# Graph network forward pass with masked attention and per-edge message layers

A Trainium2 kernel in raw Bass, and a series of changes to it. Each change is traced through the code, then its result is given.

Pool scatters edge counts into the dense matrix `c_flat`, and the attention layers walk it in NB = 25 blocks of 128 rows. In the first layer Scalar makes a mask of 1e30 where the count is 0, Vector takes the masked row maximum and floors it with `lowest`, Scalar and Vector form the score in `stile`, Scalar takes its exponential into `ptile`, and Vector bounds that at 1.0 and multiplies by the counts. Tensor then sums `lw` times `ptile` over the blocks in PSUM. Two passes over the edges, `p1` and `p2`, follow, and the last two layers repeat the dense attention with four score tiles in `stile4`. The semaphores `scored`, `arg_ready`, `exp_ready`, `p_ready` and `pv_done` count blocks across engines, `Steps` counts Vector's own instructions, and `barrier` separates the phases.

## The inputs

The reference program's inputs, by name, type and shape:

~~~text
x: float32 [3125, 64]
src: int32 [103125]
dst: int32 [103125]
edge_attr_64: float32 [103125, 64]
edge_attr_8: float32 [103125, 8]
edge_weight: float32 [103125]
L0_gnn_W: float32 [64, 64]
L0_gnn_a: float32 [1, 128]
L0_gnn_ln_gamma: float32 [64]
L0_gnn_ln_beta: float32 [64]
L1_gnn_Wk1: float32 [64, 64]
L1_gnn_Wk2: float32 [64, 64]
L1_gnn_Wk3: float32 [64, 576]
L1_gnn_Wv1: float32 [64, 64]
L1_gnn_Wv2: float32 [64, 64]
L1_gnn_Wv3: float32 [64, 576]
L1_gnn_W_logit: float32 [128, 4]
L1_gnn_W_out: float32 [576, 64]
L2_gnn_W: float32 [64, 64]
L2_gnn_a_src: float32 [64]
L2_gnn_a_dst: float32 [64]
L2_gnn_b: float32 [64]
L3_gnn_attn_w: float32 [128]
~~~

## The kernel

This version passes the check below. Parts that the changes do not touch are left out, as marked.

~~~python
from contextlib import ExitStack, contextmanager
import concourse.bass as bass
from concourse import mybir
P = 128
N, D, E = 3125, 64, 103125
NB = -(-N // P)
NP = NB * P
W = 808
K = 4
T = W // K
TW = K * P
S = 8
PAD_SRC, PAD_DST = NP, NP - 1
KG = 8
G, GW = W // KG, KG * P
COLS = 512
NJ = -(-N // COLS)
CROW = 3126
CSIZE = P * NB * CROW
DUMP = NP * N + 1
BEFORE = 2048.0
BIG = 1.0e30
EPS = 1e-5
HEADS = ((0, 10), (10, 28), (28, 46), (46, 64))
ORDER = (0, 2, 1, 3)
HROWS = NP + P
C_ID, C_DUMP, C_SEL, C_NID = 0, P, P + KG, P + KG + 4 * P
C_ALL = C_NID + NB
class Steps:
    def __init__(self, eng, sem):
        self.eng, self.sem, self.n, self.var = eng, sem, 0, None
    def ran(self, ins):
        ins.then_inc(self.sem, 1)
        self.n += 1
    def settle(self):
        if self.var is None:
            if self.n:
                self.eng.wait_ge(self.sem, self.n)
        else:
            self.eng.wait_ge(self.sem, self.var + self.n)
    def do(self, ins):
        self.ran(ins)
        self.settle()
    @contextmanager
    def loop(self, trips, steps):
        n = self.n
        with self.eng.Fori(0, trips) as i:
            self.var = i * steps
            yield i
            assert self.n - n == steps, (self.n - n, steps)
        self.var, self.n = None, n + trips * steps
def build(nc, x_in, src_in, dst_in, dst_before, dst_after, ea64, ea8, ew, w0, a0, gam, bet, wk1, wk2, wk3, wv1, wv2, wv3,
          wlog, wout, w2, a2s, a2d, b2, aw3, const, pair_weights, out):
    F32, BF16, I32 = mybir.dt.float32, mybir.dt.bfloat16, mybir.dt.int32
    ALU, ACT, AX = mybir.AluOpType, mybir.ActivationFunctionType, mybir.AxisListType.X
    c_flat = nc.dram_tensor("c_flat", (CSIZE, 1), F32).ap()
    c_zero_v = c_flat.rearrange("(p b f) o -> p b (f o)", p=P, b=NB)
    c_rows = c_flat[0:NP * N, :].rearrange("(b p f) o -> b p (f o)", b=NB, p=P)
    mask_rows = nc.dram_tensor("mask_rows", (NB, P, N), BF16).ap()
    pair_rows = nc.dram_tensor("pair_rows", (G, GW), F32).ap()
    h_table = nc.dram_tensor("h_table", (HROWS, D), F32).ap()
    xs_dump = nc.dram_tensor("xs_dump", (P, W * D), F32).ap()
    hs_dump = nc.dram_tensor("hs_dump", (T, 3 * D, TW), BF16).ap()
    run_rows = nc.dram_tensor("run_rows", (P * W, D), F32).ap()
    run_v = run_rows.rearrange("(p c) f -> p (c f)", p=P)
    ea64_v = ea64.rearrange("p c f -> p (c f)")
    with ExitStack() as ctx:
        def sb(name, shape, dt=F32):
            return ctx.enter_context(nc.sbuf_tensor(name, shape, dt))
        def sem(name):
            return ctx.enter_context(nc.semaphore(name))
# ... lines 72 to 90 left out
        proj = sb("proj", [P, NB, D + 2])
        main = sb("main", [D, 3, D + 2])
        vrep = sb("vrep", [D, 3, P])
        stat = sb("stat", [P, 4, NB])
        gamb = sb("gamb", [P, D])
        betb = sb("betb", [P, D])
        b2b = sb("b2b", [P, D])
        wtmp = sb("wtmp", [D, 3, D])
        vtmp = sb("vtmp", [D, 2, 2])
        ARENA = 34624
        arena = sb("arena", [P, ARENA])
        firstc = sb("firstc", [P, 2])
        lowest = sb("lowest", [P, 1])
        cnt, cnt_in, row_f = (sb(n, [P, NB])[:, :] for n in ("cnt", "cnt_in", "row_f"))
        class Carve:
            def __init__(self):
                self.at = 0
            def __call__(self, cols, dt=F32):
                words = cols if dt in (F32, I32) else -(-cols // 2)
                assert self.at + words <= ARENA, (self.at, words)
                v = arena[:, self.at:self.at + words]
                self.at += words
                return v if dt == F32 else v.bitcast(dt)
        cv = Carve()
        brow = cv(NP)
        ctile = [cv(N) for _ in range(2)]
        stile = [cv(N) for _ in range(2)]
        ptile = [cv(N) for _ in range(2)]
        mask = [cv(N, BF16)[:, 0:N] for _ in range(2)]
        spare = cv(N)
# ... lines 121 to 165 left out
        def stage():
            c = Carve()
            c.at = stage_at
            return c
# ... lines 170 to 216 left out
        ps = [ctx.enter_context(nc.psum_tensor(f"ps{i}", [P, COLS], F32)) for i in range(8)]
# ... lines 218 to 226 left out
        row_counted = sem("row_counted")
        rows_ready = sem("rows_ready")
        ln_var, ln_std, h_ready = sem("ln_var"), sem("ln_std"), sem("h_ready")
        ht_ps, ht_sb = sem("ht_ps"), sem("ht_sb")
        proj_ps, proj_sb, brow_ps, brow_sb = sem("proj_ps"), sem("proj_sb"), sem("brow_ps"), sem("brow_sb")
        c_in = [sem(f"c_in{i}") for i in range(2)]
        c4_in = [sem(f"c4_in{i}") for i in range(4)]
        mask_in = [sem(f"mask_in{i}") for i in range(4)]
        mask_out = [sem(f"mask_out{i}") for i in range(2)]
        row_maxed, bias_ready, scored = sem("row_maxed"), sem("bias_ready"), sem("scored")
        sp_go = sem("sp_go")
        masked, maxed = sem("masked"), sem("maxed")
        arg_ready, exp_ready, p_ready, pv_done = (
            sem("arg_ready"), sem("exp_ready"), sem("p_ready"), sem("pv_done"))
        mt_ps, mt_sb, diag_sb, mrow_ps, mrow_sb = (
            sem("mt_ps"), sem("mt_sb"), sem("diag_sb"), sem("mrow_ps"), sem("mrow_sb"))
        ot_sb, agg_ps = sem("ot_sb"), sem("agg_ps")
        act_q, act_a = sem("act_q"), sem("act_a")
        table_out = sem("table_out")
        ea_in = [sem(f"ea_in{i}") for i in range(2)]
        gathered = [sem(f"gathered{i}") for i in range(2)]
        xs_out = [sem(f"xs_out{i}") for i in range(2)]
        hs_out = [sem(f"hs_out{i}") for i in range(2)]
        tr_ps, eat_sb, u_ready, ut_ps, ut_sb = (
            sem("tr_ps"), sem("eat_sb"), sem("u_ready"), sem("ut_ps"), sem("ut_sb"))
        idx_ready = sem("idx_ready")
# ... lines 253 to 271 left out
        def barrier(eng, k):
            eng.drain().then_inc(phase, 1)
            eng.wait_ge(phase, 5 * k)
        def at(sem_, value, eng):
            if not (isinstance(value, int) and value <= 0):
                eng.wait_ge(sem_, value)
        def fence(eng, go):
            eng.sem_inc(go, 1)
        block = ctx.enter_context(nc.Block())
        def by_four(loop, first, last, body):
            n = (last - first) // 4
            with loop(n) as i:
                for j in range(first, first + 4):
                    body(i * 4 + j, j % 4, i + j // 4, i * 2 + j // 2)
            for b in range(first + 4 * n, last):
                body(b, b % 4, b // 4, b // 2)
        @block.sync
        def _(sp):
# ... lines 290 to 315 left out
            sp.wait_ge(pairs_out, 16)
            def load_group(g, par, turn):
                if turn is not None:
                    sp.wait_ge(group_ready, turn)
                sp.dma_start(fb[par], pair_rows[bass.ds(g, 1), :].to_broadcast([P, GW])).then_inc(fb_in[par], 16)
            load_group(0, 0, None)
            load_group(1, 1, None)
# ... lines 323 to 326 left out
            barrier(sp, 1)
            def load_pass(rows, tiles, arrived, used, base):
                n = len(tiles)
                def one(b, r, quarter=None, half=None):
                    if not (isinstance(b, int) and b < n):
                        sp.wait_ge(used, b + (base + 1 - n))
                        if not isinstance(b, int):
                            fence(sp, sp_go)
                    sp.dma_start(tiles[r % n], rows[bass.ds(b, 1), :, :].rearrange("o p f -> (o p) f")).then_inc(arrived[r % n], 16)
                for b in range(n):
                    one(b, b)
                by_four(lambda m: sp.Fori(0, m), n, NB, one)
            def load4(b, r):
                sp.dma_start(ctile4[r % 4], c_rows[bass.ds(b, 1), :, :].rearrange("o p f -> (o p) f")).then_inc(c4_in[r % 4], 16)
            def store_mask(b, r):
                sp.wait_ge(masked, b + 1)
                if not isinstance(b, int):
                    fence(sp, sp_go)
                sp.dma_start(mask_rows[bass.ds(b, 1), :, :].rearrange("o p f -> (o p) f"), mask[r % 2]).then_inc(mask_out[r % 2], 16)
            def turn4(b, r, quarter, half):
                store_mask(b, r)
                sp.wait_ge(p_ready, b - 1)
                if not isinstance(b, int):
                    fence(sp, sp_go)
                load4(b + 2, r + 2)
# ... lines 352 to 379 left out
            for s_ in range(S):
                half = s_ % 2
                sp.dma_start(wo[s_ // 2][half * D:(half + 1) * D, :], wout_v[s_]).then_inc(wloaded, 16)
            def p1_load(t, par):
                sp.dma_start(ea[par], ea64_v[:, bass.ds(t * (K * D), K * D)]).then_inc(ea_in[par], 16)
            def p1_stores(t, par, xs_n, h2_n):
                if xs_n is not None:
                    sp.wait_ge(gathered[par], xs_n)
                    sp.dma_start(xs_dump[:, bass.ds(t * (K * D), K * D)], xs[par]).then_inc(xs_out[par], 16)
                if h2_n is not None:
                    sp.wait_ge(hs_ready, t)
                    sp.dma_start(hs_dump[bass.ds(t - 1, 1), :, :].rearrange("o (k d) n -> (o d) k n", k=3), hs[1 - par][0:D, :, :]).then_inc(hs_out[1 - par], 16)
            full = 2 * K * 16
            p1_load(0, 0)
# ... lines 394 to 416 left out
            def p2_rows(t, par):
                sp.dma_start(xs2[par], xs_dump[:, bass.ds(t * (K * D), K * D)]).then_inc(tile_in[par], 16)
            def p2_hidden(t, par):
                for k in range(2):
                    sp.dma_start(hv[par][k], hs_dump[bass.ds(t, 1), k * D:k * D + P, :].rearrange("o p f -> (o p) f")).then_inc(hidden_in[par], 16)
            def p2_store(t, par):
                sp.wait_ge(run_sb, t + 1)
                sp.dma_start(run_v[:, bass.ds(t * (K * D), K * D)], run[par]).then_inc(run_out[par], 16)
            def p2_turn(t, par, store=True, rows=True):
                sp.wait_ge(y_ps, t * 5 - 5)
                p2_hidden(t, par)
                if store:
                    p2_store(t - 3, 1 - par)
                if rows:
                    sp.wait_ge(xa_sb, t)
                    p2_rows(t + 1, 1 - par)
# ... lines 433 to 459 left out
        def _(pool):
            pool.wait_ge(rows_ready, 1)
            for b in range(NB):
                if b >= 4:
                    pool.wait_ge(row_counted, b - 3)
                pool.indirect_dma_start(out=found[b % 4], out_offset=None, in_=dst_in,
                                        in_offset=bass.IndirectOffsetOnAxis(ap=row_i[:, b:b + 1], axis=0)).then_inc(row_found[b % 4], 16)
            pool.wait_ge(c_zeroed, 16 * NB)
            def scatter(g, par):
                pool.wait_ge(group_ready, g + 1)
                if not isinstance(g, int):
                    fence(pool, pool_go)
                for k in range(KG):
                    pool.indirect_dma_start(out=c_flat, out_offset=bass.IndirectOffsetOnAxis(ap=cidx[par][:, k:k + 1], axis=0),
                                            in_=count[par][:, k:k + 1], in_offset=None,
                                            compute_op=ALU.add, oob_is_err=True).then_inc(scattered, 16)
                pool.wait_ge(scattered, (g + 1) * (16 * KG))
            with pool.Fori(0, (G - 1) // 2) as i:
                scatter(i * 2, 0)
                scatter(i * 2 + 1, 1)
            scatter(G - 1, 0)
            barrier(pool, 1)
            barrier(pool, 2)
            barrier(pool, 3)
            for v in (w1[0], w1[1], w2kk, w2v, k3[4], wo[4], wo[5], sht[0], sht[1]):
                z = pool.memset(v, 0.0)
            z.then_inc(setup_p, 1)
            def p1_gather(t, par, n):
                if n is not None:
                    pool.wait_ge(xs_out[par], n * 16)
                    pool.wait_ge(u_ready, t - 1)
                pool.wait_ge(idx_ready, t + 1)
                if not isinstance(t, int):
                    fence(pool, pool_go)
                for k in range(2 * K):
                    to = (xs, xd)[k // K][par]
                    pool.indirect_dma_start(out=to[:, (k % K) * D:(k % K + 1) * D], out_offset=None, in_=h_table,
                                            in_offset=bass.IndirectOffsetOnAxis(ap=gidx[par][:, k:k + 1], axis=0)).then_inc(gathered[par], 16)
            p1_gather(0, 0, None)
            p1_gather(1, 1, None)
# ... lines 500 to 522 left out
            p2_xa(1, 1, 16)
            with pool.Fori(0, (T - 2) // 2) as i:
                for r in range(2):
                    p2_xa(i * 2 + (2 + r), r, i * 16 + 32)
            barrier(pool, 7)
            pool.wait_ge(chain_d, 14)
            pool.indirect_dma_start(out=run_rows, out_offset=bass.IndirectOffsetOnAxis(ap=first_end[:, 0:1], axis=0),
                                    in_=carryc[:, :], in_offset=None, compute_op=ALU.add, oob_is_err=True).then_inc(carry_out, 16)
            pool.wait_ge(carry_out, 16)
            for b in range(NB):
                pool.indirect_dma_start(out=got[:, b, :], out_offset=None, in_=run_rows,
                                        in_offset=bass.IndirectOffsetOnAxis(ap=end_i[:, b:b + 1], axis=0)).then_inc(sums_in, 16)
            barrier(pool, 8)
            for k in range(2):
                barrier(pool, 9 + k)
        @block.tensor
        def _(pe):
            pe.wait_ge(consts, 32)
            pe.wait_ge(setup_d, 4)
            pe.matmul(ps[0][:, 0:P], ones[:, :], diag0, start=True, stop=True).then_inc(setup_a, 1)
            pe.wait_ge(wloaded, 16 * 11)
            for k in range(2):
                last = pe.transpose(ps[1 + k][0:D, 0:D], wtmp[:, k, :], ident[0:D, 0:D])
            last.then_inc(setup_a, 1)
            pe.wait_ge(setup_d, 5)
            pe.matmul(ps[3][0:D, 0:2], wtmp[:, 0, :], vtmp[:, 0, :], start=True, stop=True)
            pe.matmul(ps[4][0:D, 0:2], wtmp[:, 2, :], vtmp[:, 1, :], start=True, stop=True).then_inc(setup_a, 1)
            pe.wait_ge(setup_d, 6)
            def node_stage(k, layer):
# ... lines 552 to 562 left out
                for j in range(NJ):
# ... lines 564 to 566 left out
                    pe.matmul(ps[(4 + j) % 8][:, 0:n], vrep[:, k, :], ht[:, j * COLS:j * COLS + n], start=True, stop=True).then_inc(brow_ps, 1)
            def sums(base, rows):
                def body(b, par, i):
                    pe.wait_ge(p_ready, b + (base + 1))
                    if not isinstance(b, int):
                        fence(pe, pe_go)
                    for j in range(NJ):
                        n = min(COLS, N - j * COLS)
                        last = pe.matmul(ps[j][0:rows, 0:n], lw[par][:, 0:rows], ptile[par][:, j * COLS:j * COLS + n],
                                         start=isinstance(b, int) and b == 0, stop=isinstance(b, int) and b == NB - 1)
                    last.then_inc(pv_done, 1)
                body(0, 0, 0)
                with pe.Fori(0, (NB - 3) // 2) as i:
# ... lines 580 to 583 left out
            def back(k, rows):
                pe.wait_ge(ot_sb, NJ * (k + 1))
                pe.wait_ge(ot_clear, k + 1)
                for b in range(NB):
                    last = pe.transpose(ps[b // 7][:, (b % 7) * rows:(b % 7 + 1) * rows], ot[0:rows, b * P:(b + 1) * P], ident[0:rows, 0:rows])
                    if b % 7 == 6 or b == NB - 1:
                        last.then_inc(agg_ps, 1)
# ... lines 591 to 597 left out
            def p1(t, par, front, heavy, late, n):
                q = 1 - par
                wait = lambda s_, v: at(s_, v, pe)
                def guard():
                    if not isinstance(t, int):
                        fence(pe, pe_go)
                def tb(j):
                    wait(bt_sb, (t - 1) * 4 + j - 1)
                    if j == 0:
                        wait(ut_sb, t * 2)
                    guard()
                    pe.matmul(ps[5 + j % 2][:, :], sel[:, j, :], sht[q], start=True, stop=True).then_inc(tb_ps, 1)
                def kmm(j):
                    wait(bt_sb, (t - 1) * 4 + j + 1)
                    guard()
                    last = pe.matmul(ps[7][D:P, :], k3[j], bt[j], start=j == 0, stop=j == 3)
                    if j == 3:
                        last.then_inc(yk_ps, 1)
# ... lines 616 to 618 left out
                if late:
                    wait(prod_sb, t - 1)
                    wait(lg_sb, t - 2)
                    wait(eat_sb, min(t, T) if isinstance(t, int) else t)
                    guard()
                    for c in range(K):
# ... lines 625 to 685 left out
            barrier(pe, 4)
            def flip(n, out_rows, src, cols):
                pe.wait_ge(chain_d, n)
                pe.transpose(out_rows, src, ident[0:cols, 0:cols]).then_inc(chain_p, 1)
            flip(1, ps[0][0:4, 0:P], repl[:, 0:4], P)
            flip(2, ps[1][0:4, 0:P], repl[:, 4:8], P)
# ... lines 692 to 697 left out
            def p2(t, par, front, heavy, late, n=None):
                q = 1 - par
                wait = lambda s_, v: at(s_, v, pe)
                def guard():
                    if not isinstance(t, int):
                        fence(pe, pe_go)
                def tb(j):
                    wait(dt_sb, (t - 1) * 4 + j - 1)
                    guard()
                    pe.matmul(ps[3 + j % 2][:, :], sel[:, j, :], sht2[q], start=True, stop=True).then_inc(tv_ps, 1)
                def y(j):
                    wait(vt_sb, (t - 1) * 5 + j - 1)
                    guard()
                    bank = ps[5 + (j + q) % 2]
                    for k in range(3):
                        if j < 4:
                            last = pe.matmul(bank[:, :], v3[j][k], hv[q][k // 2], start=k == 0, stop=k == 2)
                        else:
                            for half in range(2):
                                last = pe.matmul(bank[half * D:(half + 1) * D, 0:TW // 2], v3[j][k][:, 0:D],
                                                 hv[q][k // 2][:, half * (TW // 2):(half + 1) * (TW // 2)], start=k == 0, stop=k == 2)
                    last.then_inc(y_ps, 1)
                def om(j):
                    if j < 4:
                        half = j % 2 * D
                        return pe.matmul(ps[7][half:half + D, :], wo[j], vt[j], start=j < 2, stop=False)
                    for k in range(2):
                        last = pe.matmul(ps[7][k * D:(k + 1) * D, k * (TW // 2):(k + 1) * (TW // 2)], wo[4 + k], vt[4], start=False, stop=True)
                    return last
# ... lines 727 to 803 left out
        def _(act):
            def deviation(n):
                act.wait_ge(ln_var, n)
                act.activation(stat[:, 3, :], stat[:, 2, :], ACT.Sqrt, bias=eps[:, :], scale=1.0 / D).then_inc(ln_std, 1)
            def node_stage(k):
                for j in range(NJ):
                    n = min(COLS, NP - j * COLS)
                    act.wait_ge(ht_ps, NJ * k + j + 1)
                    act.activation(ht[:, j * COLS:j * COLS + n], ps[j][0:D, 0:n], ACT.Copy).then_inc(ht_sb, 1)
                for j in range(NJ):
                    n = min(COLS, NP - j * COLS)
                    act.wait_ge(brow_ps, NJ * k + j + 1)
                    act.activation(brow[:, j * COLS:j * COLS + n], ps[(4 + j) % 8][:, 0:n], ACT.Copy).then_inc(brow_sb, 1)
            def evac(k, rows):
                act.wait_ge(pv_done, NB * (k + 1))
                for j in range(NJ):
                    n = min(COLS, N - j * COLS)
                    act.activation(ot[0:rows, j * COLS:j * COLS + n], ps[j][0:rows, 0:n], ACT.Copy).then_inc(ot_sb, 1)
            deviation(1)
            node_stage(0)
            barrier(act, 1)
            def l0_mask(b, r, quarter, half):
                act.wait_ge(c4_in[r], quarter * 16 + 16)
                if not (isinstance(b, int) and b < 2):
                    act.wait_ge(row_maxed, b - 1)
                    act.wait_ge(mask_out[r % 2], half * 16)
                act.activation(mask[r % 2], ctile4[r], ACT.Relu, bias=big[:, :], scale=-BIG).then_inc(masked, 1)
            def l0_score(b, r):
                act.wait_ge(bias_ready, b + 1)
                at(exp_ready, b - 1, act)
                act.activation(stile[r % 2], brow[:, 0:N], ACT.Identity, bias=mx[r][:, 0:1], scale=0.2).then_inc(scored, 1)
            def l0_exp(b, r):
                act.wait_ge(arg_ready, b + 1)
                at(pv_done, b - 1, act)
                act.activation(ptile[r % 2], stile[r % 2], ACT.Exp).then_inc(exp_ready, 1)
            def l0_turn(b, r, quarter, half):
                l0_exp(b, r)
                l0_score(b + 2, (r + 2) % 4)
                l0_mask(b + 3, (r + 3) % 4, quarter + (r + 3) // 4, half + (r % 2 + 3) // 2)
            l0_mask(0, 0, 0, 0)
            l0_mask(1, 1, 0, 0)
            l0_score(0, 0)
            l0_mask(2, 2, 0, 1)
            l0_score(1, 1)
            l0_turn(0, 0, 0, 0)
            l0_turn(1, 1, 0, 0)
            by_four(lambda n: act.Fori(0, n), 2, NB - 3, l0_turn)
            l0_exp(NB - 3, (NB - 3) % 4)
            l0_score(NB - 1, (NB - 1) % 4)
# ... lines 853 to 860 left out
            def keep_logits(t):
                at(lg_ps, t - 1, act)
                act.activation(logit[:, bass.ds((t - 2) * K, K), :], ps[0][:, 256:256 + 4 * K].rearrange("p (c h) -> p c h", h=4), ACT.Copy).then_inc(lg_sb, 1)
            def components(t, par):
                at(ut_ps, t - 1, act)
                act.activation(shcur[par][:, :, :], split[:, bass.ds(t * K, K), :], ACT.Copy).then_inc(sh_ready, 1)
            def p1(t, par, late=True, ahead=True):
                wait = lambda s_, v: at(s_, v, act)
                wait(tr_ps, t + 1)
                wait(h1_ps, t - 1)
# ... lines 871 to 907 left out
            def p2(t, par, front, late):
                wait = lambda s_, v: at(s_, v, act)
                if late:
                    wait(msg_ps, t - 1)
# ... lines 912 to 931 left out
            barrier(act, 8)
            for k, layer in enumerate((2, 3)):
                deviation(4 + k)
                node_stage(1 + k)
                for j in range(NJ):
                    n = min(COLS, NP - j * COLS)
                    act.wait_ge(mrow_ps, NJ * k + j + 1)
                    act.activation(big_m[:, j * COLS:j * COLS + n], ps[j][:, 0:n], ACT.Copy).then_inc(mrow_sb, 1)
                def score(b, r):
                    act.activation(stile4[r], big_m[:, 0:N], ACT.Identity,
                                   bias=proj[:, bass.ds(b, 1), D:D + 1].rearrange("p b f -> p (b f)")).then_inc(scored, 1)
                def exp(b, r):
                    act.wait_ge(arg_ready, b + (NB * (1 + k) + 1))
                    at(pv_done, b + (NB * (1 + k) - 1), act)
                    act.activation(ptile[r % 2], stile4[r], ACT.Exp).then_inc(exp_ready, 1)
                def turn(b, r, quarter, half):
                    exp(b, r)
                    act.wait_ge(exp_ready, b + (NB * (1 + k) + 1))
                    score(b + 4, r)
                act.wait_ge(mrow_ready, k + 1)
                for b in range(4):
                    score(b, b)
                by_four(lambda n: act.Fori(0, n), 0, NB - 4, turn)
                for b in range(NB - 4, NB):
                    exp(b, b % 4)
# ... lines 957 to 962 left out
        def _(dve):
            st = Steps(dve, dve_steps)
            do, ran, settle = st.do, st.ran, st.settle
            V = nc.vector
            def signal(s_):
                dve.drain().then_inc(s_, 1)
# ... lines 969 to 1019 left out
            def bc(v):
                return v.rearrange("p (b o) -> p b o", o=1).to_broadcast([P, NB, D])
            def norm(src, dest, n, relu=0):
                do(V.tensor_reduce(out=stat[:, 0, :], in_=src, op=ALU.add, axis=AX))
                do(V.tensor_scalar(stat[:, 1, :], stat[:, 0, :], 1.0 / D, None, ALU.mult))
                do(V.tensor_tensor(dest, src, bc(stat[:, 1, :]), ALU.subtract))
                do(V.tensor_tensor(tmp_n[:, :, :], dest, dest, ALU.mult))
                V.tensor_reduce(out=stat[:, 2, :], in_=tmp_n[:, :, :], op=ALU.add, axis=AX).then_inc(ln_var, 1)
                dve.wait_ge(ln_std, n)
                do(V.reciprocal(out=stat[:, 0, :], in_=stat[:, 3, :]))
                do(V.tensor_tensor(dest, dest, bc(stat[:, 0, :]), ALU.mult))
                if relu:
                    V.tensor_scalar(dest, dest, 0.0, None, ALU.max).then_inc(h_ready, 1)
                    dve.wait_ge(h_ready, relu)
            def node_stage(k, layer):
                norm(x[:, :, :], h[:, :, :], (1, 3, 4, 5)[layer], layer + 1)
                for g in range(4):
                    n = min(7, NB - 7 * g)
                    dve.wait_ge(proj_ps, 4 * k + g + 1)
                    V.tensor_copy(out=proj[:, 7 * g:7 * g + n, :], in_=ps[g][:, 0:n * (D + 2)].rearrange("p (b f) -> p b f", b=n)).then_inc(proj_sb, 1)
                dve.wait_ge(proj_sb, 4 * (k + 1))
                dve.wait_ge(brow_sb, NJ * (k + 1))
            node_stage(0, 0)
            for b in range(NB):
                dve.wait_ge(row_found[b % 4], 16 * (b // 4 + 1))
                ran(V.scalar_tensor_tensor(junk_w, found[b % 4], nid[:, b:b + 1], ones_w, ALU.is_le, ALU.mult, accum_out=cnt_in[:, b:b + 1]))
                settle()
                V.scalar_tensor_tensor(junk_w, found[b % 4], nid[:, b:b + 1], ones_w, ALU.is_equal, ALU.mult, accum_out=exist[:, b:b + 1]).then_inc(row_counted, 1)
                dve.wait_ge(row_counted, b + 1)
            ran(V.tensor_scalar(exist[:, :], exist[:, :], 1.0, None, ALU.min))
# ... lines 1050 to 1052 left out
            def group(g, par, n):
                dve.wait_ge(fb_in[par], n * 16)
                if not (isinstance(g, int) and g < 2):
                    dve.wait_ge(scattered, (g - 1) * (16 * KG))
                p4 = pairs[:, bass.ds(g * KG, KG)]
                for k in range(KG):
                    ran(V.scalar_tensor_tensor(products[k], fb[par], pairs[:, bass.ds(g * KG + k, 1)], wj[:, k, :],
                                               ALU.is_equal, ALU.mult, accum_out=count[par][:, k:k + 1]))
                ran(V.tensor_tensor(delta, dump, p4, ALU.subtract))
                settle()
                do(V.scalar_tensor_tensor(later, count[par], BEFORE, delta, ALU.is_ge, ALU.mult))
                V.tensor_tensor(cidx[par], later, p4, ALU.add).then_inc(group_ready, 1)
# ... lines 1065 to 1074 left out
            barrier(dve, 1)
            def l0_top(b, r, between=None):
                sc = proj[:, bass.ds(b, 1), D:D + 1].rearrange("p b f -> p (b f)")
                dve.wait_ge(masked, b + 1)
                if not isinstance(b, int):
                    fence(dve, dve_go)
                m = mx[r]
                V.tensor_tensor_reduce(out=unused, in0=brow[:, 0:N], in1=mask[r % 2], scale=1.0, scalar=-3.0e38,
                                       op0=ALU.subtract, op1=ALU.max, accum_out=m[:, 0:1]).then_inc(row_maxed, 1)
                if between:
                    between()
                dve.wait_ge(row_maxed, b + 1)
                do(V.tensor_scalar(m[:, 1:2], m[:, 0:1], lowest[:, :], sc, ALU.max, ALU.add))
                do(V.scalar_tensor_tensor(m[:, 2:3], m[:, 1:2], 0.2, m[:, 1:2], ALU.mult, ALU.max))
                ran(V.tensor_scalar(m[:, 1:2], m[:, 2:3], -1.0, sc, ALU.mult, ALU.add))
                V.scalar_tensor_tensor(m[:, 0:1], sc, 0.2, m[:, 2:3], ALU.mult, ALU.subtract).then_inc(bias_ready, 1)
            def l0_mid(b, r):
                dve.wait_ge(scored, b + 1)
                V.scalar_tensor_tensor(stile[r % 2], brow[:, 0:N], mx[r][:, 1:2], stile[r % 2], ALU.add, ALU.max).then_inc(arg_ready, 1)
            def l0_back(b, r):
                at(pv_done, b - 1, dve)
                dve.wait_ge(exp_ready, b + 1)
                m, par = mx[r], r % 2
                ran(V.scalar_tensor_tensor(ptile[par], ptile[par], 1.0, ctile4[r], ALU.min, ALU.mult, accum_out=m[:, 3:4]))
                settle()
                do(V.tensor_scalar(m[:, 2:3], m[:, 3:4], 0.0, m[:, 3:4], ALU.is_equal, ALU.add))
                do(V.reciprocal(out=m[:, 2:3], in_=m[:, 2:3]))
                V.tensor_scalar(lw[par][:, 0:D], proj[:, bass.ds(b, 1), 0:D].rearrange("p b f -> p (b f)"), m[:, 2:3], None, ALU.mult).then_inc(p_ready, 1)
            def l0_turn(b, r, quarter, half):
                l0_top(b + 2, (r + 2) % 4, lambda: l0_mid(b + 1, (r + 1) % 4))
                l0_back(b, r)
            do(V.tensor_reduce(out=lowest[:, :], in_=brow[:, 0:N], op=ALU.min, axis=AX))
            l0_top(0, 0)
            l0_top(1, 1)
            l0_mid(0, 0)
            l0_turn(0, 0, 0, 0)
            l0_turn(1, 1, 0, 0)
            by_four(lambda n: st.loop(n, 4 * 6), 2, NB - 2, l0_turn)
            l0_mid(NB - 1, (NB - 1) % 4)
            l0_back(NB - 2, (NB - 2) % 4)
            l0_back(NB - 1, (NB - 1) % 4)
            def collect(k, rows):
                for g in range(4):
                    n = min(7, NB - 7 * g)
                    dve.wait_ge(agg_ps, 4 * k + g + 1)
                    ran(V.tensor_copy(out=agg[:, 7 * g:7 * g + n, 0:rows], in_=ps[g][:, 0:n * rows].rearrange("p (b f) -> p b f", b=n)))
                settle()
            def row_bc(v):
                return v.rearrange("p (o f) -> p o f", o=1).to_broadcast([P, NB, D])
            def clear_tail(k):
                dve.wait_ge(pv_done, NB * (k + 1))
                V.memset(ot[:, N:NP], 0.0).then_inc(ot_clear, 1)
            clear_tail(0)
# ... lines 1128 to 1136 left out
            def split_components(n, squared):
                dve.wait_ge(split_in, n)
                if squared:
                    do(V.tensor_tensor(sh, sh, sh, ALU.mult))
                v, r = (a.rearrange("p (c s) -> p c s", s=S) for a in (sh, rest))
                do(V.tensor_copy(out=split[:, :, 0:S], in_=v))
                do(V.tensor_tensor(r, v, split[:, :, 0:S], ALU.subtract))
                do(V.tensor_copy(out=split[:, :, S:2 * S], in_=r))
                do(V.tensor_tensor(split[:, :, 2 * S:3 * S], r, split[:, :, S:2 * S], ALU.subtract))
# ... lines 1146 to 1167 left out
            def both(t, par, n):
                dve.wait_ge(gathered[par], n)
                at(ut_ps, t - 1, dve)
                a, b_ = (v[par].rearrange("p (c o f) -> p c o f", c=K, o=1).to_broadcast([P, K, 2, D]) for v in (xs, xd))
                V.tensor_tensor(u[par].rearrange("p (c o f) -> p c o f", c=K, o=2), a, b_, ALU.mult).then_inc(u_ready, 1)
            def indices(t, par):
                V.tensor_copy(out=gidx[par][:, :], in_=gidx_all[:, bass.ds(t, 1), :].rearrange("p t k -> p (t k)")).then_inc(idx_ready, 1)
            def p1(t, par, n=None, m=None):
                q = 1 - par
                wait = lambda s_, v: at(s_, v, dve)
                def times(j):
                    wait(tb_ps, (t - 1) * 4 + j + 1)
                    wait(h2k_sb, t)
                    wait(yk_ps, t - 1)
                    V.tensor_tensor(bt[j], ps[5 + j % 2][:, :], h2k[q], ALU.mult).then_inc(bt_sb, 1)
# ... lines 1183 to 1219 left out
            def flipped():
                exchange[0] += 1
                signal(chain_d)
                dve.wait_ge(chain_p, exchange[0])
# ... lines 1224 to 1260 left out
            def per_edge(v):
                return v.rearrange("p (c o) -> p c o", o=1).to_broadcast([P, W, 4])
# ... lines 1263 to 1270 left out
            do(V.tensor_tensor(logit, logit, seg, ALU.mult))
            V.tensor_scalar(logit, logit, 0.0, None, ALU.max).then_inc(act_q, 1)
            barrier(dve, 5)
            split_components(48, False)
            barrier(dve, 6)
            do(V.memset(run[1], 0.0))
            def p2(t, par, heavy, late, n):
                q = 1 - par
                wait = lambda s_, v: at(s_, v, dve)
                def rows(j):
                    wait(tv_ps, (t - 1) * 4 + j + 1)
                    wait(xat_sb, t * 2)
                    wait(vt_sb, (t - 1) * 5 + j - 1)
                    V.tensor_tensor(dt_[j % 2], ps[3 + j % 2][:, :], xat[q], ALU.mult).then_inc(dt_sb, 1)
                def values(j):
                    wait(y_ps, (t - 1) * 5 + j + 1)
                    wait(dt_sb, (t - 1) * 4 + min(j, 3) + 1)
                    wait(half_ps if j < 2 else msg_ps, t - 1)
                    if j < 4:
                        V.tensor_tensor(vt[j], ps[5 + (j + q) % 2][:, :], dt_[j % 2], ALU.mult).then_inc(vt_sb, 1)
                    else:
                        V.tensor_tensor(vt[4], ps[5 + q][:, 0:TW // 2], x0t[q], ALU.mult).then_inc(vt_sb, 1)
# ... lines 1293 to 1343 left out
            for k, layer in enumerate((2, 3)):
# ... lines 1345 to 1348 left out
                def score(b):
                    return proj[:, bass.ds(b, 1), D:D + 1].rearrange("p b f -> p (b f)")
                def largest(b, r, quarter, half):
                    dve.wait_ge(mask_in[r], quarter * 16 + (16 + (7 if r == 0 else 6) * 16 * k))
                    at(maxed, b + NB * k, dve)
                    V.scalar_tensor_tensor(big_m[:, 0:N], mask4[r], score(b), big_m[:, 0:N], ALU.subtract, ALU.max,
                                           reverse0=True).then_inc(maxed, 1)
                largest(0, 0, 0, 0)
                by_four(lambda n: dve.Fori(0, n), 1, NB, largest)
                for j in range(NJ):
                    n = min(4, NB - 4 * j)
                    dve.wait_ge(mt_ps, NJ * k + j + 1)
                    V.tensor_reduce(out=mxt[:, 4 * j:4 * j + n], in_=ps[j][:, 0:n * P].rearrange("p (b n) -> p b n", b=n),
                                    op=ALU.max, axis=AX).then_inc(mt_sb, 1)
                for j in range(NJ):
                    n = min(4, NB - 4 * j)
                    dve.wait_ge(mt_sb, NJ * k + j + 1)
                    V.tensor_tensor(m_row[:, 4 * j * P:(4 * j + n) * P].rearrange("p (b n) -> p b n", b=n),
                                    ident.rearrange("p (o n) -> p o n", o=1).to_broadcast([P, n, P]),
                                    mxt[:, 4 * j:4 * j + n].rearrange("p (b o) -> p b o", o=1).to_broadcast([P, n, P]), ALU.mult).then_inc(diag_sb, 1)
                dve.wait_ge(mrow_sb, NJ * (k + 1))
                do(V.tensor_scalar(slope_score[:, :], proj[:, :, D], slope, None, ALU.mult))
                do(V.tensor_tensor(m_row, big_m, brow, ALU.add))
                do(V.scalar_tensor_tensor(m_row, m_row, slope, m_row, ALU.mult, ALU.max))
                do(V.tensor_tensor(big_m, brow, m_row, ALU.subtract))
                do(V.scalar_tensor_tensor(brow, brow, slope, m_row, ALU.mult, ALU.subtract))
                signal(mrow_ready)
                def mid(b, r):
                    dve.wait_ge(scored, b + (NB * (1 + k) + 1))
                    V.scalar_tensor_tensor(stile4[r], brow[:, 0:N], slope_score[:, bass.ds(b, 1)], stile4[r], ALU.add, ALU.max).then_inc(arg_ready, 1)
                def rear(b, r, half):
                    par = r % 2
                    dve.wait_ge(exp_ready, b + (1 + NB * (1 + k)))
                    dve.wait_ge(c_in[par], half * 16 + (1 + (13 - par) * k) * 16)
                    at(pv_done, b + (NB * (1 + k) - 1), dve)
                    ran(V.scalar_tensor_tensor(ptile[par], ptile[par], 1.0, ctile[par], ALU.min, ALU.mult))
                    V.tensor_scalar(lw[par][:, 0:D], proj[:, bass.ds(b, 1), 0:D].rearrange("p b f -> p (b f)"), 1.0, None, ALU.mult).then_inc(p_ready, 1)
                def turn(b, r, quarter, half):
                    mid(b + 2, (r + 2) % 4)
                    rear(b, r, half)
                mid(0, 0)
                mid(1, 1)
                by_four(lambda n: st.loop(n, 4), 0, NB - 2, turn)
                for b in range(NB - 2, NB):
                    rear(b, b % 4, b // 2)
                clear_tail(1 + k)
                collect(1 + k, D + 1)
                do(V.tensor_scalar(stat[:, 0, :], agg[:, :, D], 1e-9, None, ALU.max))
                do(V.reciprocal(out=stat[:, 1, :], in_=stat[:, 0, :]))
                do(V.tensor_tensor(agg[:, :, 0:D], agg[:, :, 0:D], bc(stat[:, 1, :]), ALU.mult))
                if layer == 2:
                    do(V.tensor_tensor(agg[:, :, 0:D], agg[:, :, 0:D], row_bc(b2b[:, :]), ALU.add))
                    do(V.tensor_scalar(h[:, :, :], agg[:, :, 0:D], 0.3, None, ALU.mult))
                    do(V.tensor_tensor(h[:, :, :], h[:, :, :], agg[:, :, 0:D], ALU.max))
                else:
                    V.tensor_scalar(h[:, :, :], agg[:, :, 0:D], 0.0, None, ALU.min).then_inc(act_q, 1)
                    dve.wait_ge(act_a, 3)
                    do(V.tensor_scalar(tmp_n[:, :, :], tmp_n[:, :, :], -1.0, None, ALU.add))
                    do(V.tensor_scalar(h[:, :, :], agg[:, :, 0:D], 0.0, None, ALU.max))
                    do(V.tensor_tensor(h[:, :, :], h[:, :, :], tmp_n[:, :, :], ALU.add))
                do(V.tensor_tensor(x[:, :, :], x[:, :, :], h[:, :, :], ALU.add))
# ... lines 1410 to 1412 left out
_INPUTS = ("x", "src", "dst", "dst_before", "dst_after", "edge_attr_64", "edge_attr_8", "edge_weight",
# ... lines 1414 to 1417 left out
def kernel(**inputs):
# ... lines 1419 to 1422 left out
    def rows(a, fill, shape):
        a = np.asarray(a)
        full = np.full((P * W,) + a.shape[1:], fill, a.dtype)
        full[:E] = a
        return full.reshape(shape)
# ... lines 1428 to 1450 left out
    for name in _INPUTS:
        a = np.ascontiguousarray(arrays[name])
        feed[f"in_{name}"] = a
        args.append(nc.dram_tensor(f"in_{name}", a.shape, mybir.dt.from_np(a.dtype), kind="ExternalInput").ap())
    out = nc.dram_tensor("out", (N, D), mybir.dt.float32, kind="ExternalOutput").ap()
# ... lines 1456 to 1458 left out
~~~

## The check

Each version is built for the chip and then run in the instruction-level simulator with its race detector on. The run must end, and the outputs must be finite and agree with the reference within bounds. A version can fail by a data race (a PSUM bank conflict among them), a semaphore race, a deadlock, NaN or inf, wrong values, a read of memory that it has not written, or a refusal by the build. The simulator fills memory that was never written with NaN and refuses most reads of bytes that still belong to an earlier tile.

## Change 1, to the kernel above

~~~diff
--- before.py
+++ after.py
@@ -21,6 +21,7 @@
 BEFORE = 2048.0
 BIG = 1.0e30
 EPS = 1e-5
+POOL_COLS = 2560
 HEADS = ((0, 10), (10, 28), (28, 46), (46, 64))
 ORDER = (0, 2, 1, 3)
 HROWS = NP + P
@@ -100,7 +101,6 @@
         ARENA = 34624
         arena = sb("arena", [P, ARENA])
         firstc = sb("firstc", [P, 2])
-        lowest = sb("lowest", [P, 1])
         cnt, cnt_in, row_f = (sb(n, [P, NB])[:, :] for n in ("cnt", "cnt_in", "row_f"))
         class Carve:
             def __init__(self):
@@ -236,8 +236,8 @@
         row_maxed, bias_ready, scored = sem("row_maxed"), sem("bias_ready"), sem("scored")
         sp_go = sem("sp_go")
         masked, maxed = sem("masked"), sem("maxed")
-        arg_ready, exp_ready, p_ready, pv_done = (
-            sem("arg_ready"), sem("exp_ready"), sem("p_ready"), sem("pv_done"))
+        arg_ready, clamped, exp_ready, p_ready, pv_done = (
+            sem("arg_ready"), sem("clamped"), sem("exp_ready"), sem("p_ready"), sem("pv_done"))
         mt_ps, mt_sb, diag_sb, mrow_ps, mrow_sb = (
             sem("mt_ps"), sem("mt_sb"), sem("diag_sb"), sem("mrow_ps"), sem("mrow_sb"))
         ot_sb, agg_ps = sem("ot_sb"), sem("agg_ps")
@@ -479,6 +479,15 @@
                 scatter(i * 2 + 1, 1)
             scatter(G - 1, 0)
             barrier(pool, 1)
+            def clamp(tiles, base, cols):
+                def body(b, r, quarter, half):
+                    pool.wait_ge(arg_ready, b + (base + 1))
+                    if not isinstance(b, int):
+                        fence(pool, pool_go)
+                    tile = tiles[r % len(tiles)][:, 0:cols]
+                    pool.tensor_scalar(tile, tile, 0.0, None, ALU.min).then_inc(clamped, 1)
+                by_four(lambda n: pool.Fori(0, n), 0, NB, body)
+            clamp(stile, 0, N)
             barrier(pool, 2)
             barrier(pool, 3)
             for v in (w1[0], w1[1], w2kk, w2v, k3[4], wo[4], wo[5], sht[0], sht[1]):
@@ -534,6 +543,7 @@
                                         in_offset=bass.IndirectOffsetOnAxis(ap=end_i[:, b:b + 1], axis=0)).then_inc(sums_in, 16)
             barrier(pool, 8)
             for k in range(2):
+                clamp(stile4, NB * (1 + k), POOL_COLS)
                 barrier(pool, 9 + k)
         @block.tensor
         def _(pe):
@@ -833,7 +843,7 @@
                 at(exp_ready, b - 1, act)
                 act.activation(stile[r % 2], brow[:, 0:N], ACT.Identity, bias=mx[r][:, 0:1], scale=0.2).then_inc(scored, 1)
             def l0_exp(b, r):
-                act.wait_ge(arg_ready, b + 1)
+                act.wait_ge(clamped, b + 1)
                 at(pv_done, b - 1, act)
                 act.activation(ptile[r % 2], stile[r % 2], ACT.Exp).then_inc(exp_ready, 1)
             def l0_turn(b, r, quarter, half):
@@ -941,7 +951,7 @@
                     act.activation(stile4[r], big_m[:, 0:N], ACT.Identity,
                                    bias=proj[:, bass.ds(b, 1), D:D + 1].rearrange("p b f -> p (b f)")).then_inc(scored, 1)
                 def exp(b, r):
-                    act.wait_ge(arg_ready, b + (NB * (1 + k) + 1))
+                    act.wait_ge(clamped, b + (NB * (1 + k) + 1))
                     at(pv_done, b + (NB * (1 + k) - 1), act)
                     act.activation(ptile[r % 2], stile4[r], ACT.Exp).then_inc(exp_ready, 1)
                 def turn(b, r, quarter, half):
@@ -1084,7 +1094,7 @@
                 if between:
                     between()
                 dve.wait_ge(row_maxed, b + 1)
-                do(V.tensor_scalar(m[:, 1:2], m[:, 0:1], lowest[:, :], sc, ALU.max, ALU.add))
+                do(V.tensor_scalar(m[:, 1:2], m[:, 0:1], sc, None, ALU.add))
                 do(V.scalar_tensor_tensor(m[:, 2:3], m[:, 1:2], 0.2, m[:, 1:2], ALU.mult, ALU.max))
                 ran(V.tensor_scalar(m[:, 1:2], m[:, 2:3], -1.0, sc, ALU.mult, ALU.add))
                 V.scalar_tensor_tensor(m[:, 0:1], sc, 0.2, m[:, 2:3], ALU.mult, ALU.subtract).then_inc(bias_ready, 1)
@@ -1095,7 +1105,7 @@
                 at(pv_done, b - 1, dve)
                 dve.wait_ge(exp_ready, b + 1)
                 m, par = mx[r], r % 2
-                ran(V.scalar_tensor_tensor(ptile[par], ptile[par], 1.0, ctile4[r], ALU.min, ALU.mult, accum_out=m[:, 3:4]))
+                ran(V.scalar_tensor_tensor(ptile[par], ptile[par], 1.0, ctile4[r], ALU.mult, ALU.mult, accum_out=m[:, 3:4]))
                 settle()
                 do(V.tensor_scalar(m[:, 2:3], m[:, 3:4], 0.0, m[:, 3:4], ALU.is_equal, ALU.add))
                 do(V.reciprocal(out=m[:, 2:3], in_=m[:, 2:3]))
@@ -1103,7 +1113,6 @@
             def l0_turn(b, r, quarter, half):
                 l0_top(b + 2, (r + 2) % 4, lambda: l0_mid(b + 1, (r + 1) % 4))
                 l0_back(b, r)
-            do(V.tensor_reduce(out=lowest[:, :], in_=brow[:, 0:N], op=ALU.min, axis=AX))
             l0_top(0, 0)
             l0_top(1, 1)
             l0_mid(0, 0)
@@ -1375,20 +1384,22 @@
                 signal(mrow_ready)
                 def mid(b, r):
                     dve.wait_ge(scored, b + (NB * (1 + k) + 1))
-                    V.scalar_tensor_tensor(stile4[r], brow[:, 0:N], slope_score[:, bass.ds(b, 1)], stile4[r], ALU.add, ALU.max).then_inc(arg_ready, 1)
+                    do(V.scalar_tensor_tensor(stile4[r], brow[:, 0:N], slope_score[:, bass.ds(b, 1)], stile4[r], ALU.add, ALU.max))
+                    tail = stile4[r][:, POOL_COLS:N]
+                    V.tensor_scalar(tail, tail, 0.0, None, ALU.min).then_inc(arg_ready, 1)
                 def rear(b, r, half):
                     par = r % 2
                     dve.wait_ge(exp_ready, b + (1 + NB * (1 + k)))
                     dve.wait_ge(c_in[par], half * 16 + (1 + (13 - par) * k) * 16)
                     at(pv_done, b + (NB * (1 + k) - 1), dve)
-                    ran(V.scalar_tensor_tensor(ptile[par], ptile[par], 1.0, ctile[par], ALU.min, ALU.mult))
+                    ran(V.tensor_tensor(ptile[par], ptile[par], ctile[par], ALU.mult))
                     V.tensor_scalar(lw[par][:, 0:D], proj[:, bass.ds(b, 1), 0:D].rearrange("p b f -> p (b f)"), 1.0, None, ALU.mult).then_inc(p_ready, 1)
                 def turn(b, r, quarter, half):
                     mid(b + 2, (r + 2) % 4)
                     rear(b, r, half)
                 mid(0, 0)
                 mid(1, 1)
-                by_four(lambda n: st.loop(n, 4), 0, NB - 2, turn)
+                by_four(lambda n: st.loop(n, 8), 0, NB - 2, turn)
                 for b in range(NB - 2, NB):
                     rear(b, b % 4, b // 2)
                 clear_tail(1 + k)
~~~

The change moves the upper bound of one from after the exponential to a clamp at zero before it, done on Pool and partly on Vector and signalled through `clamped`, and drops `lowest`. Two things are to be checked: whether each clamp of `stile` and `stile4` is ordered between its writer and its reader, and whether a row without edges still gives finite values in `l0_top` and `l0_back`.

`l0_mid` writes `stile[r % 2]` and adds 1 to `arg_ready`. The Pool body waits for `b + (base + 1)`, writes in place and adds 1 to `clamped`, for which `l0_exp` waits at `b + 1`. `l0_score` refills the tile only after `exp_ready` shows the exponential two blocks back. `by_four` from 0 to 25 makes 6 x 4 + 1 = 25 clamps per call, so bases 0, 25 and 50 match the waits of `l0_exp` and `exp`.

In `mid`, `do` waits for the full write before the tail (columns 2560 to 3124) is clamped, the wait that the Trainium skill (VectorE: DVE Perf Modes) asks for. `arg_ready` follows the tail, and Pool takes columns 0 to 2559. `score(b + 4, r)` waits for exponential b. One counted step each in `mid` and `rear`, times four, is the 8 of `st.loop(n, 8)`.

A row without edges has a masked maximum near -1e30, leaky value -2e29 and biases near +2e29. Pool turns 2e29 into 0, the exponential is 1, and count 0 makes `ptile` 0. The sum is 0, `ALU.is_equal` makes it 1, and `lw` is `proj` times 1: finite.

Verdict: it passes the check.

Result: the version passed the check.

## Change 2, to the kernel above

~~~diff
--- before.py
+++ after.py
@@ -100,7 +100,6 @@
         ARENA = 34624
         arena = sb("arena", [P, ARENA])
         firstc = sb("firstc", [P, 2])
-        lowest = sb("lowest", [P, 1])
         cnt, cnt_in, row_f = (sb(n, [P, NB])[:, :] for n in ("cnt", "cnt_in", "row_f"))
         class Carve:
             def __init__(self):
@@ -1084,7 +1083,7 @@
                 if between:
                     between()
                 dve.wait_ge(row_maxed, b + 1)
-                do(V.tensor_scalar(m[:, 1:2], m[:, 0:1], lowest[:, :], sc, ALU.max, ALU.add))
+                do(V.tensor_scalar(m[:, 1:2], m[:, 0:1], sc, None, ALU.add))
                 do(V.scalar_tensor_tensor(m[:, 2:3], m[:, 1:2], 0.2, m[:, 1:2], ALU.mult, ALU.max))
                 ran(V.tensor_scalar(m[:, 1:2], m[:, 2:3], -1.0, sc, ALU.mult, ALU.add))
                 V.scalar_tensor_tensor(m[:, 0:1], sc, 0.2, m[:, 2:3], ALU.mult, ALU.subtract).then_inc(bias_ready, 1)
@@ -1103,7 +1102,6 @@
             def l0_turn(b, r, quarter, half):
                 l0_top(b + 2, (r + 2) % 4, lambda: l0_mid(b + 1, (r + 1) % 4))
                 l0_back(b, r)
-            do(V.tensor_reduce(out=lowest[:, :], in_=brow[:, 0:N], op=ALU.min, axis=AX))
             l0_top(0, 0)
             l0_top(1, 1)
             l0_mid(0, 0)
~~~

The change removes `lowest` and its reduction, so `l0_top` adds the score to the masked row maximum directly, without a floor. Two things are to be checked: whether a row without edges still leaves finite values in `ptile` and `lw` after `l0_back`, and whether the Vector steps counted by `st` still order `mx` and agree with the loop's total.

A row without edges has count 0 in every column, and block 24 holds such rows: 25 x 128 = 3200 rows serve 3125 nodes, so 75 rows belong to none. `l0_mask` gives 1e30 there, and the subtract-and-max in `l0_top` leaves about -1e30 in `m[:, 0:1]`. With no floor, `m[:, 1:2]` is -1e30 and the leaky form `m[:, 2:3]` is -2e29. Subtracting that makes both biases +2e29.

`l0_score` writes 0.2 times `brow` plus 2e29, `l0_mid` keeps a maximum near 2e29, and `l0_exp` takes its exponential. fp32 overflows for arguments above about 88.7, so these rows of `ptile` become inf in all 3125 columns. `l0_back` comes afterwards: its `ALU.min` with 1.0 and count 0 would give 0, and `lw` would be `proj` times 1. The sums would therefore be unharmed; the check's rule against inf is what breaks.

The step count holds. The changed `tensor_scalar` is still a `do`, so four turns make 4 x 6 = 24, and the deleted reduction lay outside the loop.

Verdict: it produces NaN or inf.

Result: the version produced NaN or inf.

~~~text
NonfiniteError: dt.float32@arena_set+9450:[[34624, 128], [1, 3125]]_acted has 234375 nonfinite elements, 58.59375%
~~~

## Change 3, to the kernel above

~~~diff
--- before.py
+++ after.py
@@ -236,8 +236,8 @@
         row_maxed, bias_ready, scored = sem("row_maxed"), sem("bias_ready"), sem("scored")
         sp_go = sem("sp_go")
         masked, maxed = sem("masked"), sem("maxed")
-        arg_ready, exp_ready, p_ready, pv_done = (
-            sem("arg_ready"), sem("exp_ready"), sem("p_ready"), sem("pv_done"))
+        arg_ready, clamped, exp_ready, p_ready, pv_done = (
+            sem("arg_ready"), sem("clamped"), sem("exp_ready"), sem("p_ready"), sem("pv_done"))
         mt_ps, mt_sb, diag_sb, mrow_ps, mrow_sb = (
             sem("mt_ps"), sem("mt_sb"), sem("diag_sb"), sem("mrow_ps"), sem("mrow_sb"))
         ot_sb, agg_ps = sem("ot_sb"), sem("agg_ps")
@@ -479,6 +479,15 @@
                 scatter(i * 2 + 1, 1)
             scatter(G - 1, 0)
             barrier(pool, 1)
+            def clamp(tiles, base, cols):
+                def body(b, r, quarter, half):
+                    pool.wait_ge(arg_ready, b + (base + 1))
+                    if not isinstance(b, int):
+                        fence(pool, pool_go)
+                    tile = tiles[r % len(tiles)][:, 0:cols]
+                    pool.tensor_scalar(tile, tile, 0.0, None, ALU.min).then_inc(clamped, 1)
+                by_four(lambda n: pool.Fori(0, n), 0, NB, body)
+            clamp(stile, 0, N)
             barrier(pool, 2)
             barrier(pool, 3)
             for v in (w1[0], w1[1], w2kk, w2v, k3[4], wo[4], wo[5], sht[0], sht[1]):
~~~

The change adds a semaphore `clamped` and a Pool pass that bounds each `stile` tile at zero in place after `arg_ready`, with the other engines' code left unchanged. Two things are to be checked: whether the Pool write of `stile` is ordered against the read in `l0_exp`, and whether it is ordered against the later write of the same tile in `l0_score`.

For block 0, `l0_mid(0, 0)` writes `stile[0]` and raises `arg_ready` to 1. Two engines wait for that value: the Pool body with `b + (base + 1)` = 1, and `l0_exp(0, 0)` with `act.wait_ge(arg_ready, b + 1)` = 1. Pool then writes columns 0 to 3124 of `stile[0]` in place, while Scalar reads the same columns for the exponential. Pool signals `clamped`, a semaphore new in this diff, and no added line waits for it. The write and the read are released together with nothing between them: a race on `stile[0]`.

The next writer of that tile is `l0_score(2, 2)`. It waits for `bias_ready` 3 and `exp_ready` 1. The latter proves that exponential 0 is done, and so that `arg_ready` had reached 1; it proves nothing about Pool. This second race comes later, because Scalar's `l0_turn(0, ...)` runs `l0_exp` before `l0_score`.

The first race alone would keep the values, since `l0_back` bounds the exponential at 1.0 anyway. The second can put old scores over new ones on a chip.

Verdict: it fails with a data race.

Result: the version failed with a data race.

~~~text
RaceCondition: Single-core race (core 0)
READ(arena) without proper synchronization with prior op WRITE(arena) which is Pool instruction #839, but this READ is only synchronized with Pool instructions through #837.
Prior Instruction I-921 :  PL TensorScalarPtr out=[dt.float32@arena_set+9450:[[34624, 128], [1, 3125]]] in=[dt.float32@arena_set+9450:[[34624, 128], [1, 3125]], 0] op0=AluOpType.min reverse0=False op1=AluOpType.bypass reverse1=False apply_transpose=False is_tensor_scalar_addr=False is_scalar_tensor_tensor=False is_tensor_tensor_scan=False negate_second_output=False  update:S[clamped]++1
Current Instruction I-2768 : ACT Activation wait:S[arg_ready]>=1 out=[dt.float32@arena_set+15700:[[34624, 128], [1, 3125]]] in=[dt.float32@arena_set+9450:[[34624, 128], [1, 3125]], 0, 1, 0] func=ActivationFunctionType.Exp  update:S[exp_ready]++1
~~~
